# A change to a kernel

A Trainium2 kernel in raw Bass. Each change is traced through the code before it is run; then its result is given, and at the end why.

## The inputs

From the reference program:

~~~python
kernel_name = 'mk_gnn_preln_d4_gnn_r32_7aa908'
~~~

The reference program's inputs, by name, type and shape:

~~~text
x: float32 [1024, 128]
src: int32 [16384]
dst: int32 [16384]
edge_weight: float32 [16384]
L0_gnn_Wm1: float32 [256, 256]
L0_gnn_bm1: float32 [256]
L0_gnn_Wm2: float32 [256, 256]
L0_gnn_bm2: float32 [256]
L0_gnn_Wn1: float32 [512, 512]
L0_gnn_bn1: float32 [512]
L0_gnn_Wn2: float32 [512, 128]
L0_gnn_bn2: float32 [128]
L1_gnn_W0: float32 [128, 128]
L1_gnn_a_src0: float32 [4, 32]
L1_gnn_a_dst0: float32 [4, 32]
L1_gnn_b0: float32 [128]
L1_gnn_W1: float32 [128, 128]
L1_gnn_a_src1: float32 [4, 32]
L1_gnn_a_dst1: float32 [4, 32]
L1_gnn_b1: float32 [128]
L1_gnn_W2: float32 [128, 128]
L1_gnn_a_src2: float32 [4, 32]
L1_gnn_a_dst2: float32 [4, 32]
L1_gnn_b2: float32 [128]
L1_gnn_ln0_g: float32 [128]
L1_gnn_ln0_b: float32 [128]
L1_gnn_ln1_g: float32 [128]
L1_gnn_ln1_b: float32 [128]
L2_gnn_W: float32 [128, 128]
L2_gnn_b: float32 [128]
L3_gnn_W1: float32 [128, 128]
L3_gnn_b1: float32 [128]
L3_gnn_W2: float32 [128, 128]
L3_gnn_b2: float32 [128]
~~~

## The kernel

This version passes the check below. Parts that the changes do not touch are left out, as marked.

~~~python
from contextlib import ExitStack
import concourse.bass as bass
from concourse import mybir
from concourse.alu_op_type import AluOpType as ALU
P = 128
N, E, D = 1024, 16384, 128
NB = N // P
T = E // P
F2 = 2 * D
PAIR = 2 * P
NPAIR = E // PAIR + NB
NCH = 2 * NPAIR
NASK = NPAIR + 2
HEADS, C = 4, 32
CAP = 10
LN_EPS = 1e-5
SLOPE = 0.2
FRAC = 1.0 / 1024.0
FAR = -1e30
BANK = 512
fp32, bf16, fp16 = mybir.dt.float32, mybir.dt.bfloat16, mybir.dt.float16
i32, u32, i16 = mybir.dt.int32, mybir.dt.uint32, mybir.dt.int16
ACT = mybir.ActivationFunctionType
AX = mybir.AxisListType
class Chain:
    def __init__(self, eng, sem):
        self.eng, self.sem, self.count, self.base = eng, sem, 0, 0
    def __call__(self, ins):
        ins.then_inc(self.sem, 1)
        self.count += 1
        self.eng.wait_ge(self.sem, self.base + self.count)
def gnn_kernel(nc, I, out):
    ctx = ExitStack()
    with ctx:
        sems = {}
        def S(name):
            if name not in sems:
                sems[name] = ctx.enter_context(nc.semaphore(name))
            return sems[name]
        def sb(name, shape, dt=fp32):
            return ctx.enter_context(nc.sbuf_tensor(name, shape, dt))
        PS = ctx.enter_context(nc.psum_tensor("PS", [P, 8 * BANK], fp32))
        def bank(k, n=1):
            return PS[:, k * BANK:(k + n) * BANK]
        pid = sb("pid", [P, 1])
        iota = sb("iota", [P, NCH])
        iotaN = sb("iotaN", [P, N], fp16)
        ident = sb("ident", [P, P])
        before = sb("before", [P, P])
        beforeb = sb("beforeb", [P, P], bf16)
        notbefb = sb("notbefb", [P, P], bf16)
        ones = sb("ones", [P, P])
        onesb = sb("onesb", [P, P], bf16)
        x = sb("x", [P, NB, D])
        srci = sb("srci", [P, T], i32)
        dsti = sb("dsti", [P, T], i32)
        ew = sb("ew", [P, T])
        Wm1 = sb("Wm1", [P, 2, F2])
        Wm2 = sb("Wm2", [P, 2, F2])
        bm1 = sb("bm1", [P, F2])
# ... lines 61 to 64 left out
        hn = sb("hn", [P, NB, D])
# ... lines 66 to 69 left out
        hT = sb("hT", [P, N])
# ... lines 71 to 76 left out
        BT = sb("BT", [P, NB, N])
        bflat = BT[:].rearrange("p b n -> p (b n)")
        PQ = bflat[:, NB * N // 2:NB * N].rearrange("p (b t f) -> p b t f", b=NB, t=2)
        Esim = bflat[:, 0:NB * N // 2].rearrange("p (b n) -> p b n", b=NB)
        blki = sb("blki", [P, T], i32)
        blkf = sb("blkf", [P, T])
        H = sb("H", [P, NB, T])
        cs = sb("cs", [P, NB, T])
        onesT = sb("onesT", [P, NB * T], bf16)
        tot = sb("tot", [P, NB])
# ... lines 87 to 93 left out
        lo = sb("lo", [P, T])
        hi = sb("hi", [P, T])
        key = sb("key", [P, T])
        RING = 4
        m2s = sb("m2s", [P, 2, F2])
        OHlo = m2s[:].rearrange("p k f -> p (k f)").rearrange("p (r n) -> p r n", r=RING)
        KV = sb("KV", [P, RING, 2, NCH])
        tabs = sb("tabs", [P, 2 * NB + 1], i32)
        skey = sb("skey", [P, NCH], i32)
        sew = sb("sew", [P, 3, NCH])
        sew0 = sb("sew0", [P, NCH])
        sewb = sb("sewb", [P, NCH], bf16)
        ssrc = sb("ssrc", [P, NCH], i32)
        gidx = sb("gidx", [P, NASK, 4], i32)
        gsrc, sdst = gidx[:, 0:NPAIR, 0:2], gidx[:, 0:NPAIR, 2:4]
        paired = lambda t: t[:].rearrange("p (g k) -> p g k", k=2)
        srcl = sb("srcl", [P, NCH])
        dstf = sb("dstf", [P, NCH])
        valid = sb("valid", [P, NCH])
        rngp = sb("rngp", [P, 2, NCH])
        rngm = sb("rngm", [P, 2, NCH])
# ... lines 115 to 118 left out
        G = sb("G", [P, 2, 2, 2, F2])
        MS = sb("MS", [P, 2, F2])
        m1T = sb("m1T", [P, 4, P])
        OHs = sb("OHs", [P, 2, P], bf16)
# ... lines 123 to 125 left out
        OHd = sb("OHd", [P, 2, N + P], bf16)
        prod = sb("prod", [P, 2, P])
        rank = sb("rank", [P, 2])
        keepv = sb("keepv", [P, 2])
        msum = sb("msum", [P, 2, N])
        CT = sb("CT", [P, NB, N], i16)
        sqj = sb("sqj", [P, D])
        cntf = sb("cntf", [P, N])
        zeros = hn[:].rearrange("p b f -> p (b f)").bitcast(bf16)
        Ptab = nc.dram_tensor("Ptab", [N, F2], fp32, kind="Internal").ap()
        Qtab = nc.dram_tensor("Qtab", [N, F2], fp32, kind="Internal").ap()
# ... lines 137 to 142 left out
        SK = n1T[:].rearrange("p m n -> p (m n)").bitcast(bf16).rearrange("p (b n) -> p b n", b=NB)
        Wg = sb("Wg", [P, 4, D])
        WgT = sb("WgT", [P, 4, D])
        acol = sb("acol", [P, 3, 2])
        headm = sb("headm", [P, HEADS])
        Acols = sb("Acols", [P, 3, 2 * HEADS])
        EXT = D + 2 * HEADS
# ... lines 150 to 153 left out
        identb = sb("identb", [P, P], bf16)
        HX = sb("HX", [P, NB, HEADS, C + 1])
        AL = sb("AL", [P, NB, 2 * HEADS])
# ... lines 157 to 165 left out
        SKT = sb("SKT", [P, NB, N], bf16)
        TT = [H[:].rearrange("p b t -> p (b t)"), cs[:].rearrange("p b t -> p (b t)")]
        Eb = [cntf[:], hnT[:]]
        EC = [G[:, i, :, :, :].rearrange("p t k f -> p (t k f)") for i in range(2)]
        Brow = msum
        junk = [OHd[:, i, 0:N] for i in range(2)]
        OT = KV[:].rearrange("p r k c -> p (r k c)")[0:C + 1, 0:N]
        Y = hn
# ... lines 174 to 177 left out
        HP = msum[:].rearrange("p i n -> p (i n)").bitcast(bf16)[:, 0:3 * NB * (D + 1)]\
# ... lines 179 to 184 left out
        def _(eng):
# ... lines 186 to 190 left out
            eng.dma_start(Wm2[:], I["L0_gnn_Wm2"].rearrange("(k p) n -> p k n", p=P)).then_inc(S("wm_loaded"), 16)
            eng.dma_start(bm1[:], I["L0_gnn_bm1"].partition_broadcast(P)).then_inc(S("wm_loaded"), 16)
            eng.dma_start(bm2[:], I["L0_gnn_bm2"].rearrange("(a n) -> a n", a=1)).then_inc(S("wm_loaded"), 16)
            for l in range(3):
                eng.dma_start(Wg[:, l, :], I[f"L1_gnn_W{l}"]).then_inc(S("wg_loaded"), 16)
                for i, a in enumerate(("src", "dst")):
                    eng.dma_start(acol[:, l, i:i + 1], I[f"L1_gnn_a_{a}{l}"].rearrange("h (c o) -> (h c) o", o=1))\
                       .then_inc(S("wg_loaded"), 16)
                eng.dma_start(bg[:, l, :], I[f"L1_gnn_b{l}"].partition_broadcast(P)).then_inc(S("wg_loaded"), 16)
            for l in range(2):
                eng.dma_start(lng[:, l, :], I[f"L1_gnn_ln{l}_g"].partition_broadcast(P)).then_inc(S("wg_loaded"), 16)
                eng.dma_start(lnb[:, l, :], I[f"L1_gnn_ln{l}_b"].partition_broadcast(P)).then_inc(S("wg_loaded"), 16)
            eng.dma_start(Wg[:, 3, :], I["L2_gnn_W"]).then_inc(S("wg_loaded"), 16)
            eng.wait_ge(S("P_ready"), NB)
            eng.wait_ge(S("Q_ready"), NB)
            eng.dma_start(Ptab.rearrange("(b p) f -> p b f", p=P), PQ[:, :, 0, :]).then_inc(S("tables_stored"), 16)
            eng.dma_start(Qtab.rearrange("(b p) f -> p b f", p=P), PQ[:, :, 1, :]).then_inc(S("tables_stored"), 16)
            eng.wait_ge(S("tables_stored"), 32)
            eng.dma_start(Wn2[:], I["L0_gnn_Wn2"].rearrange("(k p) n -> p k n", p=P)).then_inc(S("wn_loaded"), 16)
# ... lines 210 to 225 left out
        def _(eng):
            g = nc.gpsimd
            g.iota(pid[:], pattern=[[0, 1]], base=0, channel_multiplier=1,
                   allow_small_or_imprecise_dtypes=True).then_inc(S("iotas"), 1)
            g.iota(iota[:], pattern=[[1, NCH]], base=0, channel_multiplier=0,
                   allow_small_or_imprecise_dtypes=True).then_inc(S("iotas"), 1)
            g.iota(iotaN[:], pattern=[[1, N]], base=0, channel_multiplier=0,
                   allow_small_or_imprecise_dtypes=True).then_inc(S("iotas"), 1)
            eng.wait_ge(S("spans_masked"), 1)
            g.partition_all_reduce(rngm[:].rearrange("p a c -> p (a c)"), rngp[:].rearrange("p a c -> p (a c)"),
                                   P, bass.bass_isa.ReduceOp.max).then_inc(S("spans_reduced"), 1)
            eng.wait_ge(S("tabs"), 1)
            eng.wait_ge(S("tables_stored"), 32)
            eng.wait_ge(S("sorted"), 1)
            rounds = eng.value_load(tabs[0:1, 2 * NB:2 * NB + 1], min_val=2, max_val=NASK // 2)
            def gather(i, s, first=False):
                if not first:
                    eng.wait_ge(S("msg_ready"), 2 * i - 1 + s)
                g.tensor_copy(stg[:, s, :], gidx[:, bass.ds(2 * i + s, 1), :].rearrange("p o k -> p (o k)"))\
                 .then_inc(S("stg_ready"), 1)
                eng.wait_ge(S("stg_ready"), 2 * i + s + 1)
                g.sem_inc(S("pairs_asked"), 1)
                for t, tab in ((0, Ptab), (1, Qtab)):
                    for k in range(2):
                        g.indirect_dma_start(
                            out=G[:, s, t, k, :], out_offset=None, in_=tab,
                            in_offset=bass.IndirectOffsetOnAxis(ap=stg[:, s, 2 * t + k:2 * t + k + 1], axis=0),
                        ).then_inc(S(f"slot{s}_landed"), 16)
            gather(0, 0, first=True)
            g.sem_inc(S("gathered"), 1)
            gather(0, 1, first=True)
            eng.wait_ge(S("slot0_landed"), 64)
            g.sem_inc(S("gathered"), 1)
            with eng.Fori(1, rounds) as i:
                gather(i, 0)
                eng.wait_ge(S("slot1_landed"), 64 * i)
                g.sem_inc(S("gathered"), 1)
                gather(i, 1)
                eng.wait_ge(S("slot0_landed"), 64 * i + 64)
                g.sem_inc(S("gathered"), 1)
            eng.wait_ge(S("slot1_landed"), 64 * rounds)
            g.sem_inc(S("gathered"), 1)
            eng.wait_ge(S("slot0_landed"), 64 * rounds)
            g.sem_inc(S("gathers_over"), 1)
        @block.scalar
        def _(eng):
            a = nc.scalar
            def layernorm(k):
                eng.wait_ge(S(f"{k}_var"), 1)
                a.activation(sd[:], ve[:], ACT.Sqrt).then_inc(S(f"{k}_sd"), 1)
            layernorm("ln0")
            eng.wait_ge(S("ln0_Tp"), 1)
            a.activation(hT[:], bank(0, 2), ACT.Copy).then_inc(S("ln0_hT"), 1)
            for b in range(NB):
                eng.wait_ge(S("PQ_done"), b + 1)
                a.activation(PQ[:, b, 0, :], bank(2 + b % 2)[:, 0:F2], ACT.Copy).then_inc(S("P_ready"), 1)
            for b in range(NB):
                a.activation(sqj[:], h[:, b, 0:D], ACT.Square, accum_out=ssq[:, b:b + 1]).then_inc(S("squares"), 1)
                eng.wait_ge(S("squares"), b + 1)
            a.activation(nrm[:], ssq[:], ACT.Sqrt).then_inc(S("norms"), 1)
            eng.wait_ge(S("norms_inverted"), 1)
            for b in range(NB):
                a.activation(hn[:, b, :], h[:, b, 0:D], ACT.Copy, scale=nrm[:, b:b + 1]).then_inc(S("hn_ready"), 1)
            eng.wait_ge(S("hn_Tp"), 1)
            a.activation(hnT[:], bank(0, 2), ACT.Copy).then_inc(S("hnT_ready"), 1)
            for b in range(NB):
                eng.wait_ge(S("sim_done"), b + 1)
                a.activation(Esim[:, b, :], bank(2 + b % 2), ACT.Exp).then_inc(S("esim_ready"), 1)
            for b in range(NB):
                eng.wait_ge(S("u_done"), b + 1)
                a.activation(Ur[:, b, :], bank(b % 2)[:, 0:D + 1], ACT.Copy).then_inc(S("u_ready"), 1)
            eng.wait_ge(S("WgT_done"), 1)
            a.activation(WgT[:].rearrange("p l f -> p (l f)"), bank(4), ACT.Copy).then_inc(S("WgT_ready"), 1)
            a.activation(Wx[:, :, 0:D], Wg[:, 0:3, :], ACT.Copy).then_inc(S("Wx_ready"), 1)
            eng.wait_ge(S("Wa_done"), 1)
            a.activation(Wx[:, :, D:EXT], bank(4)[:, 0:3 * 2 * HEADS].rearrange("p (l c) -> p l c", l=3), ACT.Copy)\
                .then_inc(S("Wx_ready"), 1)
            eng.wait_ge(S("tabs"), 1)
            eng.wait_ge(S("sorted"), 1)
            eng.wait_ge(S("t_done"), 1)
            a.activation(m1T[:].rearrange("p k e -> p (k e)"), bank(6), ACT.Relu).then_inc(S("m1_ready"), 1)
            def scaled_onehots(g):
                for k in range(2):
                    for j in range(3):
                        a.activation(OHe[:, k, j, :], OHs[:, k, :], ACT.Copy, scale=sew[:, j, bass.ds(2 * g + k, 1)])
                eng.wait_ge(S("pair_done"), g + 1)
                a.activation(OHs32[:], OHs[:], ACT.Copy).then_inc(S("scaled_ready"), 1)
            with eng.Fori(0, NB) as b:
                g0 = eng.value_load(tabs[0:1, bass.ds(b, 1)], min_val=0, max_val=NPAIR - 2)
# ... lines 315 to 342 left out
            def transposed(k):
                eng.wait_ge(S(f"{k}_Tp"), 1)
                a.activation(hT[:], bank(0, 2), ACT.Copy).then_inc(S(f"{k}_hT"), 1)
# ... lines 346 to 355 left out
                def sums_out(hd):
                    eng.wait_ge(S("gat_pv"), HEADS * NB * l + NB * (hd + 1))
                    if hd:
                        eng.wait_ge(S("sumsT"), HEADS * l + hd)
                    a.activation(OT, bank(6, 2)[0:C + 1, :], ACT.Copy).then_inc(S("sums"), 1)
# ... lines 361 to 388 left out
        def _(eng):
            v = nc.vector
            link = Chain(eng, S("vector_chain"))
            def link_all(send):
                for b in range(NB):
                    last = send(b)
                link(last)
            def layernorm(k, src, dst, relu=True):
                link_all(lambda b: v.bn_stats(bst[:, b, :], src[:, b, :]))
                link_all(lambda b: v.bn_aggr(bmv[:, b, :], bst[:, b, :]))
                v.tensor_scalar(ve[:], bmv[:, :, 1], LN_EPS, None, ALU.add).then_inc(S(f"{k}_var"), 1)
                eng.wait_ge(S(f"{k}_sd"), 1)
                link(v.reciprocal(rstd[:], sd[:]))
                link(v.tensor_tensor(rt[:], rstd[:], rstd[:], ALU.mult))
                link(v.tensor_tensor(rt[:], rt[:], ve[:], ALU.mult))
                link(v.tensor_scalar(rt[:], rt[:], -0.5, 1.5, ALU.mult, ALU.add))
                link(v.tensor_tensor(rstd[:], rstd[:], rt[:], ALU.mult))
                link_all(lambda b: v.tensor_scalar(dst[:, b, 0:D], src[:, b, :], bmv[:, b, 0:1], rstd[:, b:b + 1],
                                                   ALU.subtract, ALU.mult))
                if relu:
                    v.tensor_scalar(dst[:, :, 0:D], dst[:, :, 0:D], 0.0, None, ALU.max).then_inc(S(f"{k}_h"), 1)
            link(v.memset(ones[:], 1.0))
            link(v.memset(onesb[:], 1.0))
            link(v.memset(onesT[:], 1.0))
            link(v.memset(bm2p[:], 0.0))
            link(v.memset(h[:, :, D:D + 1], 1.0))
            eng.wait_ge(S("iotas"), 3)
            link(v.tensor_scalar(ident[:], iota[:, 0:P], pid[:], None, ALU.is_equal))
            link(v.tensor_scalar(before[:], iota[:, 0:P], pid[:], None, ALU.is_gt))
            link(v.tensor_copy(beforeb[:], before[:]))
            link(v.tensor_scalar(notbefb[:], iota[:, 0:P], pid[:], None, ALU.is_le))
            for hd in range(HEADS):
                link(v.memset(headm[:, hd:hd + 1], 0.0))
                link(v.memset(headm[hd * C:(hd + 1) * C, hd:hd + 1], 1.0))
            link(v.memset(HX[:, :, :, C:C + 1], 1.0))
            link(v.memset(gidx[:, NPAIR:NASK, :], 0))
            v.tensor_copy(identb[:], ident[:]).then_inc(S("consts"), 1)
            eng.wait_ge(S("x_loaded"), 16)
            layernorm("ln0", x, h)
            eng.wait_ge(S("wm_loaded"), 64)
            link(v.tensor_copy(bm2p[0:1, :], bm2[:]))
            link(v.tensor_tensor(bm2r[:], bm2[:], bm2p[0:1, :], ALU.subtract))
            link(v.tensor_copy(bm2p[32:33, :], bm2r[:]))
            link(v.tensor_copy(bm2[:], bm2p[32:33, :]))
            link(v.tensor_tensor(bm2r[:], bm2r[:], bm2[:], ALU.subtract))
            v.tensor_copy(bm2p[64:65, :], bm2r[:]).then_inc(S("bm2_parts"), 1)
            for b in range(NB):
                eng.wait_ge(S("PQ_done"), b + 1)
                v.tensor_tensor(PQ[:, b, 1, :], bank(6 + b % 2)[:, 0:F2], bm1[:], ALU.add).then_inc(S("Q_ready"), 1)
            eng.wait_ge(S("norms"), 1)
            link(v.tensor_scalar(nrm[:], nrm[:], 1e-12, None, ALU.max))
            v.reciprocal(nrm[:], nrm[:]).then_inc(S("norms_inverted"), 1)
            eng.wait_ge(S("wg_loaded"), 16 * 17)
            for l in range(3):
                for i in range(2):
                    last = v.tensor_scalar(Acols[:, l, i * HEADS:(i + 1) * HEADS], headm[:], acol[:, l, i:i + 1], None,
                                           ALU.mult)
            last.then_inc(S("Acols_ready"), 1)
            eng.wait_ge(S("edges_loaded"), 48)
            link(v.tensor_scalar(blki[:], srci[:], 7, None, ALU.arith_shift_right))
            link(v.tensor_copy(blkf[:], blki[:]))
            for b in range(NB):
                link(v.tensor_scalar(H[:, b, :], blkf[:], float(b), None, ALU.is_equal))
            link(v.tensor_tensor_scan(cs[:].rearrange("p b t -> p (b t)"), onesT[:],
                                      H[:].rearrange("p b t -> p (b t)"), 0.0, ALU.mult, ALU.add))
            link(v.tensor_copy(tot[:, 0:1], cs[:, 0, T - 1:T]))
            v.tensor_tensor(tot[:, 1:NB], cs[:, 1:NB, T - 1], cs[:, 0:NB - 1, T - 1], ALU.subtract)\
                .then_inc(S("totals"), 1)
            eng.wait_ge(S("prefixed"), 1)
            link(v.tensor_scalar(npf[:], bank(6)[:, NB:2 * NB], 1.0 / PAIR, 0.5 - 0.5 / PAIR, ALU.mult, ALU.add))
            link(v.tensor_copy(npi[:], npf[:]))
# ... lines 460 to 466 left out
            link(v.tensor_tensor(pb[:], pb[:], npf[:], ALU.subtract))
            v.tensor_copy(tabs[:, 0:NB], pb[:]).then_inc(S("tabs"), 1)
            link(v.tensor_scalar(off[:], pb[:], float(PAIR), -1.0, ALU.mult, ALU.add))
            link(v.tensor_tensor(off[:], off[:], bank(6)[:, 0:NB], ALU.add))
# ... lines 471 to 480 left out
            link(v.tensor_copy(pos[:], dsti[:]))
            link(v.scalar_tensor_tensor(key[:], key[:], float(N), pos[:], ALU.mult, ALU.add))
            link(v.tensor_scalar(key[:], key[:], 1.0, None, ALU.add))
            v.memset(bank(5), 0.0).then_inc(S("sort_zeroed"), 1)
            with eng.Fori(0, T // RING) as i:
                for u in range(RING):
                    t = RING * i + u
                    eng.wait_ge(S("sort_free"), t + 1)
                    v.tensor_scalar(OHlo[:, u, :], iota[:, 0:P], lo[:, bass.ds(t, 1)], None, ALU.is_equal)
                    v.tensor_scalar(KV[:, u, 0, :], iota[:], hi[:, bass.ds(t, 1)], key[:, bass.ds(t, 1)],
                                    ALU.is_equal, ALU.mult)
                    v.tensor_scalar(KV[:, u, 1, :], iota[:], hi[:, bass.ds(t, 1)], ew[:, bass.ds(t, 1)],
                                    ALU.is_equal, ALU.mult).then_inc(S("sort_onehots"), 1)
            eng.wait_ge(S("sort_moved"), 1)
            link(v.tensor_scalar(sew0[:], bank(5)[:, 0:NCH], -1.0, None, ALU.add))
            link(v.tensor_copy(skey[:], sew0[:]))
            link(v.tensor_scalar(valid[:], sew0[:], 0.0, None, ALU.is_ge))
            link(v.tensor_scalar(ssrc[:], skey[:], 10, None, ALU.arith_shift_right))
            link(v.tensor_scalar(sdst, paired(skey), N - 1, None, ALU.bitwise_and))
            link(v.tensor_scalar(gsrc, paired(ssrc), 0, None, ALU.max))
            link(v.tensor_copy(paired(dstf), sdst))
            link(v.tensor_scalar(ssrc[:], ssrc[:], P - 1, None, ALU.bitwise_and))
            link(v.tensor_copy(srcl[:], ssrc[:]))
            link(v.scalar_tensor_tensor(srcl[:], srcl[:], 1.0, valid[:], ALU.add, ALU.mult))
            link(v.tensor_scalar(srcl[:], srcl[:], -1.0, None, ALU.add))
            link(v.tensor_scalar(paired(skey), sdst, 7, None, ALU.arith_shift_right))
            link(v.tensor_copy(sew0[:], skey[:]))
            link(v.scalar_tensor_tensor(rngp[:, 1, :], sew0[:], 1.0, valid[:], ALU.add, ALU.mult))
            link(v.tensor_scalar(sew0[:], sew0[:], -1.0, float(NB), ALU.mult, ALU.add))
            v.tensor_tensor(rngp[:, 0, :], sew0[:], valid[:], ALU.mult).then_inc(S("spans_masked"), 1)
            eng.wait_ge(S("spans_masked"), 1)
            link(v.tensor_copy(sew0[:], bank(5)[:, NCH:2 * NCH]))
            for k in range(3):
                link(v.tensor_copy(sewb[:], sew0[:]))
                link(v.tensor_copy(sew[:, k, :], sewb[:]))
                link(v.tensor_tensor(sew0[:], sew0[:], sew[:, k, :], ALU.subtract))
            eng.wait_ge(S("u_ready"), NB)
            eng.wait_ge(S("Wx_ready"), 2)
            v.memset(hn[:], 0.0).then_inc(S("sorted"), 1)
            v.memset(bank(0, 6), 0.0).then_inc(S("acc_zeroed"), 1)
            eng.wait_ge(S("spans_reduced"), 1)
            link(v.tensor_reduce(rngf[:], rngm[:].rearrange("p a (g k) -> p a g k", k=2), AX.X, ALU.max))
            link(v.tensor_scalar(rngf[:, 1, :], rngf[:, 1, :], 1.0, -1.0, ALU.max, ALU.add))
# ... lines 524 to 534 left out
            v.scalar_tensor_tensor(rngi[:], nfrom[:], float(NB), rngf[:, 1, :], ALU.mult, ALU.add)\
                .then_inc(S("spans"), 1)
            def message(g):
                slot = g & 1
                eng.wait_ge(S("gathered"), g + 2)
                eng.wait_ge(S("t_done"), g)
                v.tensor_tensor(MS[:].rearrange("p k f -> p (k f)"),
                                G[:, bass.ds(slot, 1), 0, :, :].rearrange("p o k f -> p (o k f)"),
                                G[:, bass.ds(slot, 1), 1, :, :].rearrange("p o k f -> p (o k f)"),
                                ALU.add).then_inc(S("msg_ready"), 1)
            for k in range(2):
                last = v.tensor_scalar(OHs[:, k, :], iotaN[:, 0:P], srcl[:, k:k + 1], None, ALU.is_equal)
            last.then_inc(S("src_onehots"), 1)
            for k in range(2):
                v.tensor_scalar(OHd[:, k, 0:N], iotaN[:], dstf[:, k:k + 1], None, ALU.is_equal)
            eng.wait_ge(S("gathered"), 2)
            v.tensor_tensor(MS[:], G[:, 0, 0, :, :], G[:, 0, 1, :, :], ALU.add).then_inc(S("msg_ready"), 1)
            eng.wait_ge(S("gathered"), 3)
            eng.wait_ge(S("t_done"), 1)
            v.tensor_tensor(MS[:], G[:, 1, 0, :, :], G[:, 1, 1, :, :], ALU.add).then_inc(S("msg_ready"), 1)
            with eng.Fori(0, NB) as b:
                g0 = eng.value_load(tabs[0:1, bass.ds(b, 1)], min_val=0, max_val=NPAIR - 2)
# ... lines 557 to 630 left out
                def weighted(n):
                    eng.wait_ge(S("gat_exp"), HEADS * NB * l + n + 1)
                    if n >= 2:
                        eng.wait_ge(S("gat_pv"), HEADS * NB * l + n - 1)
                    v.scalar_tensor_tensor(EC[n % 2], Eb[n % 2], 2.0, CT[:, n % NB, :], ALU.min, ALU.mult)\
                        .then_inc(S("gat_ec"), 1)
                def divide(hd):
                    eng.wait_ge(S("sumsT"), HEADS * l + hd + 1)
                    o = bank(4)[:, 0:NB * (C + 1)].rearrange("p (b c) -> p b c", c=C + 1)
                    link(v.reciprocal(rden[:], o[:, :, C]))
                    v.tensor_tensor(Y[:, :, hd * C:(hd + 1) * C], o[:, :, 0:C],
                                    rden[:].unsqueeze(2).to_broadcast([P, NB, C]), ALU.mult)\
                        .then_inc(S("head_divided"), 1)
                    eng.wait_ge(S("head_divided"), HEADS * l + hd + 1)
# ... lines 645 to 693 left out
            eng.wait_ge(S("wsum_done"), 1)
            v.tensor_tensor(hT[:], hT[:], bank(4, 2), ALU.add).then_inc(S("wsum_ready"), 1)
            link(v.tensor_tensor(x[:], x[:], every(b32[:]), ALU.add))
            eng.wait_ge(S("y3_done"), 1)
            v.tensor_tensor(x[:], x[:], nodes(2), ALU.add).then_inc(S("x_final"), 1)
        @block.tensor
        def _(eng):
            t = nc.tensor
            def transpose_nodes(src, banks):
                for b in range(NB):
                    last = t.transpose(PS[:, banks * BANK + b * P:banks * BANK + (b + 1) * P], src[:, b, 0:D], ident[:])
                return last
            eng.wait_ge(S("consts"), 1)
            eng.wait_ge(S("ln0_h"), 1)
            transpose_nodes(h, 0).then_inc(S("ln0_Tp"), 1)
            eng.wait_ge(S("ln0_hT"), 1)
            eng.wait_ge(S("wm_loaded"), 64)
            for b in range(NB):
                if b >= 2:
                    eng.wait_ge(S("P_ready"), b - 1)
                    eng.wait_ge(S("Q_ready"), b - 1)
                t.matmul(bank(2 + b % 2)[:, 0:F2], hT[:, b * P:(b + 1) * P], Wm1[:, 0, :], start=True, stop=True)
                t.matmul(bank(6 + b % 2)[:, 0:F2], hT[:, b * P:(b + 1) * P], Wm1[:, 1, :], start=True, stop=True)\
                    .then_inc(S("PQ_done"), 1)
            eng.wait_ge(S("hn_ready"), NB)
            transpose_nodes(hn, 0).then_inc(S("hn_Tp"), 1)
            eng.wait_ge(S("hnT_ready"), 1)
            eng.wait_ge(S("P_ready"), NB)
            for b in range(NB):
                other = N // 2 * (1 - b // (NB // 2))
                if b >= 2:
                    eng.wait_ge(S("esim_ready"), b - 1)
                t.matmul(bank(2 + b % 2), hnT[:, b * P:(b + 1) * P], hnT[:, other:other + N // 2],
                         start=True, stop=True).then_inc(S("sim_done"), 1)
            eng.wait_ge(S("esim_ready"), NB)
            for b in range(NB):
                if b >= 2:
                    eng.wait_ge(S("u_ready"), b - 1)
                others = range(NB // 2, NB) if b < NB // 2 else range(NB // 2)
                for i, m in enumerate(others):
                    col = b % (NB // 2) * P
                    last = t.matmul(bank(b % 2)[:, 0:D + 1], Esim[:, m, col:col + P], h[:, m, :],
                                    start=(i == 0), stop=(i == NB // 2 - 1))
                last.then_inc(S("u_done"), 1)
            eng.wait_ge(S("wg_loaded"), 16 * 17)
            for l in range(4):
                last = t.transpose(bank(4)[:, l * D:(l + 1) * D], Wg[:, l, :], ident[:])
            last.then_inc(S("WgT_done"), 1)
            eng.wait_ge(S("WgT_ready"), 1)
            eng.wait_ge(S("Acols_ready"), 1)
            for l in range(3):
                last = t.matmul(bank(4)[:, l * 2 * HEADS:(l + 1) * 2 * HEADS], WgT[:, l, :], Acols[:, l, :],
                                start=True, stop=True)
            last.then_inc(S("Wa_done"), 1)
            eng.wait_ge(S("totals"), 1)
            eng.wait_ge(S("Q_ready"), NB)
            t.matmul(bank(6)[:, 0:NB], before[:], tot[:], start=True, stop=True)
            t.matmul(bank(6)[:, NB:2 * NB], ones[:], tot[:], start=True, stop=True).then_inc(S("prefixed"), 1)
            for u in range(RING):
                t.sem_inc(S("sort_free"), 1)
            eng.wait_ge(S("sort_zeroed"), 1)
            with eng.Fori(0, T // RING) as i:
                for u in range(RING):
                    eng.wait_ge(S("sort_onehots"), RING * i + u + 1)
                    t.matmul(bank(5)[:, 0:2 * NCH], OHlo[:, u, :], KV[:, u, :, :].rearrange("p k c -> p (k c)"),
                             start=False, stop=False, skip_group_check=True).then_inc(S("sort_free"), 1)
            eng.wait_ge(S("sort_free"), T + RING)
            t.sem_inc(S("sort_moved"), 1)
            def transposes():
                for k in range(2):
                    for f in range(2):
                        last = t.transpose(bank(6)[:, (2 * f + k) * P:(2 * f + k + 1) * P],
                                           MS[:, k, f * P:(f + 1) * P], ident[:])
                last.then_inc(S("t_done"), 1)
            def second_layer(k):
                to = bank(7)[:, k * F2:(k + 1) * F2]
                t.matmul(to, onesb[:], bm2p[:], start=True, stop=False)
                t.matmul(to, m1T[:, k, :], Wm2[:, 0, :], start=False, stop=False)
                return t.matmul(to, m1T[:, 2 + k, :], Wm2[:, 1, :], start=False, stop=True)
            def ranks(pairs):
                for region, tri, k in pairs:
                    last = t.matmul(bank(5)[:, region * P:(region + 1) * P], tri[:], OHs[:, k, :],
                                    start=False, stop=False, skip_group_check=True)
                return last
            t.sem_inc(S("pair_done"), 1)
            t.sem_inc(S("ranks_done"), 1)
            t.sem_inc(S("counts_added"), 1)
            eng.wait_ge(S("bm2_parts"), 1)
            eng.wait_ge(S("sorted"), 1)
            eng.wait_ge(S("spans"), 1)
            eng.wait_ge(S("msg_ready"), 1)
            transposes()
            with eng.Fori(0, NB) as b:
                g0 = eng.value_load(tabs[0:1, bass.ds(b, 1)], min_val=0, max_val=NPAIR - 2)
                end = eng.value_load(tabs[0:1, bass.ds(b + NB, 1)], min_val=1, max_val=NPAIR - 1)
                eng.wait_ge(S("src_onehots"), g0 + 1)
                ranks(((0, beforeb, 0), (1, onesb, 0), (1, beforeb, 1))).then_inc(S("ranks_restarted"), 1)
                with eng.Fori(g0, end) as g:
                    eng.wait_ge(S("m1_ready"), g + 1)
                    eng.wait_ge(S("msg_ready"), g + 2)
                    transposes()
                    second_layer(0)
# ... lines 796 to 901 left out
                def sums_transposed(hd):
                    eng.wait_ge(S("sums"), HEADS * l + hd + 1)
                    eng.wait_ge(S("gat_rowB"), HEADS * l + min(hd + 2, HEADS))
                    for i in range(NB):
                        last = t.transpose(bank(4)[:, i * (C + 1):(i + 1) * (C + 1)], OT[:, i * P:(i + 1) * P],
                                           ident[0:C + 1, 0:C + 1])
                    last.then_inc(S("sumsT"), 1)
# ... lines 909 to 959 left out
_INS = ["x", "src", "dst", "edge_weight", "L0_gnn_Wm1", "L0_gnn_bm1", "L0_gnn_Wm2", "L0_gnn_bm2", "L0_gnn_Wn1",
# ... lines 961 to 964 left out
def kernel(**inputs):
# ... lines 966 to 970 left out
    for name in _INS:
        a = np.ascontiguousarray(inputs[name])
        arrays[f"in_{name}"] = a
        aps[name] = nc.dram_tensor(f"in_{name}", a.shape, mybir.dt.from_np(a.dtype), kind="ExternalInput").ap()
    out = nc.dram_tensor("out_x", (N, D), fp32, kind="ExternalOutput").ap()
# ... lines 976 to 979 left out
~~~

## The check

Each version is built for the chip and then run in the instruction-level simulator with its race detector on. The run must end, and the outputs must be finite and agree with the reference within bounds. A version can fail by a data race, a semaphore race, a deadlock, NaN or inf, wrong values, a read of memory that it has not written, or a refusal by the build. The simulator fills memory that was never written with NaN and refuses most reads of bytes that still belong to an earlier tile. The race detector takes semaphore waits and drains, with what follows from them, as order. Queue order serves between TensorE's matmuls and transposes, except in the row-tile case below; on another engine it does not order a compute instruction's write after an earlier compute instruction's read, whatever the distance. It also counts as data races, when nothing orders them, two engines on one PSUM bank and 32-partition quadrant, reads included; two matmuls from different row tiles of one tiling mode into one bank and quadrant; and two Pool instructions in which different Q7 cores both read or both write the same 16 partitions, the cores being counted from each operand's start partition. A wait on an engine's compute instruction covers its earlier compute instructions. Most reads of SBUF or PSUM bytes last written under another tensor's name are refused, padding included.

## Change 1, to the kernel above

~~~diff
--- before.py
+++ after.py
@@ -102,6 +102,7 @@
         skey = sb("skey", [P, NCH], i32)
         sew = sb("sew", [P, 3, NCH])
         sew0 = sb("sew0", [P, NCH])
+        sewv = sb("sewv", [P, NCH])
         sewb = sb("sewb", [P, NCH], bf16)
         ssrc = sb("ssrc", [P, NCH], i32)
         gidx = sb("gidx", [P, NASK, 4], i32)
@@ -201,8 +202,7 @@
                 eng.dma_start(lng[:, l, :], I[f"L1_gnn_ln{l}_g"].partition_broadcast(P)).then_inc(S("wg_loaded"), 16)
                 eng.dma_start(lnb[:, l, :], I[f"L1_gnn_ln{l}_b"].partition_broadcast(P)).then_inc(S("wg_loaded"), 16)
             eng.dma_start(Wg[:, 3, :], I["L2_gnn_W"]).then_inc(S("wg_loaded"), 16)
-            eng.wait_ge(S("P_ready"), NB)
-            eng.wait_ge(S("Q_ready"), NB)
+            eng.wait_ge(S("PQ_ready"), NB)
             eng.dma_start(Ptab.rearrange("(b p) f -> p b f", p=P), PQ[:, :, 0, :]).then_inc(S("tables_stored"), 16)
             eng.dma_start(Qtab.rearrange("(b p) f -> p b f", p=P), PQ[:, :, 1, :]).then_inc(S("tables_stored"), 16)
             eng.wait_ge(S("tables_stored"), 32)
@@ -231,13 +231,12 @@
                    allow_small_or_imprecise_dtypes=True).then_inc(S("iotas"), 1)
             g.iota(iotaN[:], pattern=[[1, N]], base=0, channel_multiplier=0,
                    allow_small_or_imprecise_dtypes=True).then_inc(S("iotas"), 1)
-            eng.wait_ge(S("spans_masked"), 1)
-            g.partition_all_reduce(rngm[:].rearrange("p a c -> p (a c)"), rngp[:].rearrange("p a c -> p (a c)"),
-                                   P, bass.bass_isa.ReduceOp.max).then_inc(S("spans_reduced"), 1)
+            eng.wait_ge(S("hn_Tp"), 1)
+            g.memset(hn[:], 0.0).then_inc(S("zeros_ready"), 1)
             eng.wait_ge(S("tabs"), 1)
+            rounds = eng.value_load(tabs[0:1, 2 * NB:2 * NB + 1], min_val=2, max_val=NASK // 2)
             eng.wait_ge(S("tables_stored"), 32)
-            eng.wait_ge(S("sorted"), 1)
-            rounds = eng.value_load(tabs[0:1, 2 * NB:2 * NB + 1], min_val=2, max_val=NASK // 2)
+            eng.wait_ge(S("indices_ready"), 2)
             def gather(i, s, first=False):
                 if not first:
                     eng.wait_ge(S("msg_ready"), 2 * i - 1 + s)
@@ -253,6 +252,9 @@
                         ).then_inc(S(f"slot{s}_landed"), 16)
             gather(0, 0, first=True)
             g.sem_inc(S("gathered"), 1)
+            eng.wait_ge(S("spans_masked"), 1)
+            g.partition_all_reduce(rngm[:].rearrange("p a c -> p (a c)"), rngp[:].rearrange("p a c -> p (a c)"),
+                                   P, bass.bass_isa.ReduceOp.max).then_inc(S("spans_reduced"), 1)
             gather(0, 1, first=True)
             eng.wait_ge(S("slot0_landed"), 64)
             g.sem_inc(S("gathered"), 1)
@@ -274,15 +276,17 @@
                 eng.wait_ge(S(f"{k}_var"), 1)
                 a.activation(sd[:], ve[:], ACT.Sqrt).then_inc(S(f"{k}_sd"), 1)
             layernorm("ln0")
-            eng.wait_ge(S("ln0_Tp"), 1)
-            a.activation(hT[:], bank(0, 2), ACT.Copy).then_inc(S("ln0_hT"), 1)
-            for b in range(NB):
-                eng.wait_ge(S("PQ_done"), b + 1)
-                a.activation(PQ[:, b, 0, :], bank(2 + b % 2)[:, 0:F2], ACT.Copy).then_inc(S("P_ready"), 1)
+            eng.wait_ge(S("ln0_h"), 1)
             for b in range(NB):
                 a.activation(sqj[:], h[:, b, 0:D], ACT.Square, accum_out=ssq[:, b:b + 1]).then_inc(S("squares"), 1)
                 eng.wait_ge(S("squares"), b + 1)
             a.activation(nrm[:], ssq[:], ACT.Sqrt).then_inc(S("norms"), 1)
+            eng.wait_ge(S("ln0_Tp"), 1)
+            a.activation(hT[:], bank(0, 2), ACT.Copy).then_inc(S("ln0_hT"), 1)
+            for b in range(NB):
+                eng.wait_ge(S("PQ_done"), b + 1)
+                a.activation(PQ[:, b, :, :].rearrange("p t f -> p (t f)"), bank(2 + b % 2), ACT.Copy)\
+                    .then_inc(S("PQ_ready"), 1)
             eng.wait_ge(S("norms_inverted"), 1)
             for b in range(NB):
                 a.activation(hn[:, b, :], h[:, b, 0:D], ACT.Copy, scale=nrm[:, b:b + 1]).then_inc(S("hn_ready"), 1)
@@ -301,7 +305,7 @@
             a.activation(Wx[:, :, D:EXT], bank(4)[:, 0:3 * 2 * HEADS].rearrange("p (l c) -> p l c", l=3), ACT.Copy)\
                 .then_inc(S("Wx_ready"), 1)
             eng.wait_ge(S("tabs"), 1)
-            eng.wait_ge(S("sorted"), 1)
+            eng.wait_ge(S("weights_split"), 1)
             eng.wait_ge(S("t_done"), 1)
             a.activation(m1T[:].rearrange("p k e -> p (k e)"), bank(6), ACT.Relu).then_inc(S("m1_ready"), 1)
             def scaled_onehots(g):
@@ -412,19 +416,28 @@
             link(v.memset(onesT[:], 1.0))
             link(v.memset(bm2p[:], 0.0))
             link(v.memset(h[:, :, D:D + 1], 1.0))
-            eng.wait_ge(S("iotas"), 3)
-            link(v.tensor_scalar(ident[:], iota[:, 0:P], pid[:], None, ALU.is_equal))
-            link(v.tensor_scalar(before[:], iota[:, 0:P], pid[:], None, ALU.is_gt))
-            link(v.tensor_copy(beforeb[:], before[:]))
-            link(v.tensor_scalar(notbefb[:], iota[:, 0:P], pid[:], None, ALU.is_le))
-            for hd in range(HEADS):
-                link(v.memset(headm[:, hd:hd + 1], 0.0))
-                link(v.memset(headm[hd * C:(hd + 1) * C, hd:hd + 1], 1.0))
-            link(v.memset(HX[:, :, :, C:C + 1], 1.0))
-            link(v.memset(gidx[:, NPAIR:NASK, :], 0))
-            v.tensor_copy(identb[:], ident[:]).then_inc(S("consts"), 1)
             eng.wait_ge(S("x_loaded"), 16)
             layernorm("ln0", x, h)
+            eng.wait_ge(S("edges_loaded"), 48)
+            link(v.tensor_scalar(blki[:], srci[:], 7, None, ALU.arith_shift_right))
+            link(v.tensor_copy(blkf[:], blki[:]))
+            link_all(lambda b: v.tensor_scalar(H[:, b, :], blkf[:], float(b), None, ALU.is_equal))
+            link(v.tensor_tensor_scan(cs[:].rearrange("p b t -> p (b t)"), onesT[:],
+                                      H[:].rearrange("p b t -> p (b t)"), 0.0, ALU.mult, ALU.add))
+            link(v.tensor_copy(tot[:, 0:1], cs[:, 0, T - 1:T]))
+            v.tensor_tensor(tot[:, 1:NB], cs[:, 1:NB, T - 1], cs[:, 0:NB - 1, T - 1], ALU.subtract)\
+                .then_inc(S("totals"), 1)
+            eng.wait_ge(S("iotas"), 3)
+            v.tensor_scalar(ident[:], iota[:, 0:P], pid[:], None, ALU.is_equal)
+            link(v.tensor_scalar(before[:], iota[:, 0:P], pid[:], None, ALU.is_gt))
+            v.tensor_copy(beforeb[:], before[:])
+            v.tensor_scalar(notbefb[:], iota[:, 0:P], pid[:], None, ALU.is_le)
+            v.tensor_copy(identb[:], ident[:]).then_inc(S("consts"), 1)
+            link(v.memset(headm[:], 0.0))
+            for hd in range(HEADS):
+                v.memset(headm[hd * C:(hd + 1) * C, hd:hd + 1], 1.0)
+            v.memset(gidx[:, NPAIR:NASK, :], 0)
+            link(v.memset(HX[:, :, :, C:C + 1], 1.0))
             eng.wait_ge(S("wm_loaded"), 64)
             link(v.tensor_copy(bm2p[0:1, :], bm2[:]))
             link(v.tensor_tensor(bm2r[:], bm2[:], bm2p[0:1, :], ALU.subtract))
@@ -432,9 +445,6 @@
             link(v.tensor_copy(bm2[:], bm2p[32:33, :]))
             link(v.tensor_tensor(bm2r[:], bm2r[:], bm2[:], ALU.subtract))
             v.tensor_copy(bm2p[64:65, :], bm2r[:]).then_inc(S("bm2_parts"), 1)
-            for b in range(NB):
-                eng.wait_ge(S("PQ_done"), b + 1)
-                v.tensor_tensor(PQ[:, b, 1, :], bank(6 + b % 2)[:, 0:F2], bm1[:], ALU.add).then_inc(S("Q_ready"), 1)
             eng.wait_ge(S("norms"), 1)
             link(v.tensor_scalar(nrm[:], nrm[:], 1e-12, None, ALU.max))
             v.reciprocal(nrm[:], nrm[:]).then_inc(S("norms_inverted"), 1)
@@ -444,16 +454,6 @@
                     last = v.tensor_scalar(Acols[:, l, i * HEADS:(i + 1) * HEADS], headm[:], acol[:, l, i:i + 1], None,
                                            ALU.mult)
             last.then_inc(S("Acols_ready"), 1)
-            eng.wait_ge(S("edges_loaded"), 48)
-            link(v.tensor_scalar(blki[:], srci[:], 7, None, ALU.arith_shift_right))
-            link(v.tensor_copy(blkf[:], blki[:]))
-            for b in range(NB):
-                link(v.tensor_scalar(H[:, b, :], blkf[:], float(b), None, ALU.is_equal))
-            link(v.tensor_tensor_scan(cs[:].rearrange("p b t -> p (b t)"), onesT[:],
-                                      H[:].rearrange("p b t -> p (b t)"), 0.0, ALU.mult, ALU.add))
-            link(v.tensor_copy(tot[:, 0:1], cs[:, 0, T - 1:T]))
-            v.tensor_tensor(tot[:, 1:NB], cs[:, 1:NB, T - 1], cs[:, 0:NB - 1, T - 1], ALU.subtract)\
-                .then_inc(S("totals"), 1)
             eng.wait_ge(S("prefixed"), 1)
             link(v.tensor_scalar(npf[:], bank(6)[:, NB:2 * NB], 1.0 / PAIR, 0.5 - 0.5 / PAIR, ALU.mult, ALU.add))
             link(v.tensor_copy(npi[:], npf[:]))
@@ -481,43 +481,47 @@
             link(v.tensor_copy(pos[:], dsti[:]))
             link(v.scalar_tensor_tensor(key[:], key[:], float(N), pos[:], ALU.mult, ALU.add))
             link(v.tensor_scalar(key[:], key[:], 1.0, None, ALU.add))
-            v.memset(bank(5), 0.0).then_inc(S("sort_zeroed"), 1)
-            with eng.Fori(0, T // RING) as i:
-                for u in range(RING):
-                    t = RING * i + u
-                    eng.wait_ge(S("sort_free"), t + 1)
-                    v.tensor_scalar(OHlo[:, u, :], iota[:, 0:P], lo[:, bass.ds(t, 1)], None, ALU.is_equal)
-                    v.tensor_scalar(KV[:, u, 0, :], iota[:], hi[:, bass.ds(t, 1)], key[:, bass.ds(t, 1)],
-                                    ALU.is_equal, ALU.mult)
-                    v.tensor_scalar(KV[:, u, 1, :], iota[:], hi[:, bass.ds(t, 1)], ew[:, bass.ds(t, 1)],
-                                    ALU.is_equal, ALU.mult).then_inc(S("sort_onehots"), 1)
-            eng.wait_ge(S("sort_moved"), 1)
+            for t in range(T):
+                u = t % RING
+                if t >= RING:
+                    eng.wait_ge(S("sort_free"), t - RING + 1)
+                v.tensor_scalar(OHlo[:, u, :], iota[:, 0:P], lo[:, t:t + 1], None, ALU.is_equal)
+                v.tensor_scalar(KV[:, u, 0, :], iota[:], hi[:, t:t + 1], key[:, t:t + 1], ALU.is_equal, ALU.mult)
+                v.tensor_scalar(KV[:, u, 1, :], iota[:], hi[:, t:t + 1], ew[:, t:t + 1], ALU.is_equal, ALU.mult)\
+                    .then_inc(S("sort_onehots"), 1)
+            eng.wait_ge(S("sort_free"), T)
             link(v.tensor_scalar(sew0[:], bank(5)[:, 0:NCH], -1.0, None, ALU.add))
             link(v.tensor_copy(skey[:], sew0[:]))
-            link(v.tensor_scalar(valid[:], sew0[:], 0.0, None, ALU.is_ge))
             link(v.tensor_scalar(ssrc[:], skey[:], 10, None, ALU.arith_shift_right))
-            link(v.tensor_scalar(sdst, paired(skey), N - 1, None, ALU.bitwise_and))
-            link(v.tensor_scalar(gsrc, paired(ssrc), 0, None, ALU.max))
-            link(v.tensor_copy(paired(dstf), sdst))
-            link(v.tensor_scalar(ssrc[:], ssrc[:], P - 1, None, ALU.bitwise_and))
-            link(v.tensor_copy(srcl[:], ssrc[:]))
-            link(v.scalar_tensor_tensor(srcl[:], srcl[:], 1.0, valid[:], ALU.add, ALU.mult))
-            link(v.tensor_scalar(srcl[:], srcl[:], -1.0, None, ALU.add))
+            v.tensor_scalar(sdst, paired(skey), N - 1, None, ALU.bitwise_and).then_inc(S("indices_ready"), 1)
+            v.tensor_scalar(gsrc, paired(ssrc), 0, None, ALU.max).then_inc(S("indices_ready"), 1)
+            v.tensor_copy(sewv[:], bank(5)[:, NCH:2 * NCH]).then_inc(S("sort_read"), 1)
+            eng.wait_ge(S("indices_ready"), 2)
+            v.tensor_scalar(valid[:], sew0[:], 0.0, None, ALU.is_ge)
+            v.tensor_copy(paired(dstf), sdst)
             link(v.tensor_scalar(paired(skey), sdst, 7, None, ALU.arith_shift_right))
             link(v.tensor_copy(sew0[:], skey[:]))
             link(v.scalar_tensor_tensor(rngp[:, 1, :], sew0[:], 1.0, valid[:], ALU.add, ALU.mult))
             link(v.tensor_scalar(sew0[:], sew0[:], -1.0, float(NB), ALU.mult, ALU.add))
             v.tensor_tensor(rngp[:, 0, :], sew0[:], valid[:], ALU.mult).then_inc(S("spans_masked"), 1)
-            eng.wait_ge(S("spans_masked"), 1)
-            link(v.tensor_copy(sew0[:], bank(5)[:, NCH:2 * NCH]))
+            link(v.tensor_scalar(ssrc[:], ssrc[:], P - 1, None, ALU.bitwise_and))
+            link(v.tensor_copy(srcl[:], ssrc[:]))
+            link(v.scalar_tensor_tensor(srcl[:], srcl[:], 1.0, valid[:], ALU.add, ALU.mult))
+            link(v.tensor_scalar(srcl[:], srcl[:], -1.0, None, ALU.add))
+            for k in range(2):
+                last = v.tensor_scalar(OHs[:, k, :], iotaN[:, 0:P], srcl[:, k:k + 1], None, ALU.is_equal)
+            last.then_inc(S("src_onehots"), 1)
+            for k in range(2):
+                v.tensor_scalar(OHd[:, k, 0:N], iotaN[:], dstf[:, k:k + 1], None, ALU.is_equal)
+            eng.wait_ge(S("sort_read"), 1)
             for k in range(3):
-                link(v.tensor_copy(sewb[:], sew0[:]))
+                link(v.tensor_copy(sewb[:], sewv[:]))
                 link(v.tensor_copy(sew[:, k, :], sewb[:]))
-                link(v.tensor_tensor(sew0[:], sew0[:], sew[:, k, :], ALU.subtract))
-            eng.wait_ge(S("u_ready"), NB)
-            eng.wait_ge(S("Wx_ready"), 2)
-            v.memset(hn[:], 0.0).then_inc(S("sorted"), 1)
-            v.memset(bank(0, 6), 0.0).then_inc(S("acc_zeroed"), 1)
+                if k < 2:
+                    link(v.tensor_tensor(sewv[:], sewv[:], sew[:, k, :], ALU.subtract))
+            v.tensor_copy(rank[:], sew[:, 0, 0:2]).then_inc(S("weights_split"), 1)
+            eng.wait_ge(S("gathered"), 2)
+            v.tensor_tensor(MS[:], G[:, 0, 0, :, :], G[:, 0, 1, :, :], ALU.add).then_inc(S("msg_ready"), 1)
             eng.wait_ge(S("spans_reduced"), 1)
             link(v.tensor_reduce(rngf[:], rngm[:].rearrange("p a (g k) -> p a g k", k=2), AX.X, ALU.max))
             link(v.tensor_scalar(rngf[:, 1, :], rngf[:, 1, :], 1.0, -1.0, ALU.max, ALU.add))
@@ -542,13 +546,6 @@
                                 G[:, bass.ds(slot, 1), 0, :, :].rearrange("p o k f -> p (o k f)"),
                                 G[:, bass.ds(slot, 1), 1, :, :].rearrange("p o k f -> p (o k f)"),
                                 ALU.add).then_inc(S("msg_ready"), 1)
-            for k in range(2):
-                last = v.tensor_scalar(OHs[:, k, :], iotaN[:, 0:P], srcl[:, k:k + 1], None, ALU.is_equal)
-            last.then_inc(S("src_onehots"), 1)
-            for k in range(2):
-                v.tensor_scalar(OHd[:, k, 0:N], iotaN[:], dstf[:, k:k + 1], None, ALU.is_equal)
-            eng.wait_ge(S("gathered"), 2)
-            v.tensor_tensor(MS[:], G[:, 0, 0, :, :], G[:, 0, 1, :, :], ALU.add).then_inc(S("msg_ready"), 1)
             eng.wait_ge(S("gathered"), 3)
             eng.wait_ge(S("t_done"), 1)
             v.tensor_tensor(MS[:], G[:, 1, 0, :, :], G[:, 1, 1, :, :], ALU.add).then_inc(S("msg_ready"), 1)
@@ -704,29 +701,27 @@
                     last = t.transpose(PS[:, banks * BANK + b * P:banks * BANK + (b + 1) * P], src[:, b, 0:D], ident[:])
                 return last
             eng.wait_ge(S("consts"), 1)
+            eng.wait_ge(S("totals"), 1)
+            t.matmul(bank(6)[:, 0:NB], before[:], tot[:], start=True, stop=True)
+            t.matmul(bank(6)[:, NB:2 * NB], ones[:], tot[:], start=True, stop=True).then_inc(S("prefixed"), 1)
             eng.wait_ge(S("ln0_h"), 1)
             transpose_nodes(h, 0).then_inc(S("ln0_Tp"), 1)
             eng.wait_ge(S("ln0_hT"), 1)
             eng.wait_ge(S("wm_loaded"), 64)
             for b in range(NB):
                 if b >= 2:
-                    eng.wait_ge(S("P_ready"), b - 1)
-                    eng.wait_ge(S("Q_ready"), b - 1)
-                t.matmul(bank(2 + b % 2)[:, 0:F2], hT[:, b * P:(b + 1) * P], Wm1[:, 0, :], start=True, stop=True)
-                t.matmul(bank(6 + b % 2)[:, 0:F2], hT[:, b * P:(b + 1) * P], Wm1[:, 1, :], start=True, stop=True)\
-                    .then_inc(S("PQ_done"), 1)
-            eng.wait_ge(S("hn_ready"), NB)
-            transpose_nodes(hn, 0).then_inc(S("hn_Tp"), 1)
-            eng.wait_ge(S("hnT_ready"), 1)
-            eng.wait_ge(S("P_ready"), NB)
-            for b in range(NB):
+                    eng.wait_ge(S("PQ_ready"), b - 1)
+                to = bank(2 + b % 2)
+                t.matmul(to[:, 0:F2], hT[:, b * P:(b + 1) * P], Wm1[:, 0, :], start=True, stop=True)
+                t.matmul(to[:, F2:2 * F2], hT[:, b * P:(b + 1) * P], Wm1[:, 1, :], start=True, stop=False)
+                t.matmul(to[:, F2:2 * F2], ones[0:1, :], bm1[0:1, :], start=False, stop=True).then_inc(S("PQ_done"), 1)
+            def similar(b):
                 other = N // 2 * (1 - b // (NB // 2))
                 if b >= 2:
                     eng.wait_ge(S("esim_ready"), b - 1)
                 t.matmul(bank(2 + b % 2), hnT[:, b * P:(b + 1) * P], hnT[:, other:other + N // 2],
                          start=True, stop=True).then_inc(S("sim_done"), 1)
-            eng.wait_ge(S("esim_ready"), NB)
-            for b in range(NB):
+            def matched(b):
                 if b >= 2:
                     eng.wait_ge(S("u_ready"), b - 1)
                 others = range(NB // 2, NB) if b < NB // 2 else range(NB // 2)
@@ -735,30 +730,40 @@
                     last = t.matmul(bank(b % 2)[:, 0:D + 1], Esim[:, m, col:col + P], h[:, m, :],
                                     start=(i == 0), stop=(i == NB // 2 - 1))
                 last.then_inc(S("u_done"), 1)
-            eng.wait_ge(S("wg_loaded"), 16 * 17)
-            for l in range(4):
-                last = t.transpose(bank(4)[:, l * D:(l + 1) * D], Wg[:, l, :], ident[:])
-            last.then_inc(S("WgT_done"), 1)
-            eng.wait_ge(S("WgT_ready"), 1)
-            eng.wait_ge(S("Acols_ready"), 1)
-            for l in range(3):
-                last = t.matmul(bank(4)[:, l * 2 * HEADS:(l + 1) * 2 * HEADS], WgT[:, l, :], Acols[:, l, :],
-                                start=True, stop=True)
-            last.then_inc(S("Wa_done"), 1)
-            eng.wait_ge(S("totals"), 1)
-            eng.wait_ge(S("Q_ready"), NB)
-            t.matmul(bank(6)[:, 0:NB], before[:], tot[:], start=True, stop=True)
-            t.matmul(bank(6)[:, NB:2 * NB], ones[:], tot[:], start=True, stop=True).then_inc(S("prefixed"), 1)
-            for u in range(RING):
-                t.sem_inc(S("sort_free"), 1)
-            eng.wait_ge(S("sort_zeroed"), 1)
-            with eng.Fori(0, T // RING) as i:
-                for u in range(RING):
-                    eng.wait_ge(S("sort_onehots"), RING * i + u + 1)
-                    t.matmul(bank(5)[:, 0:2 * NCH], OHlo[:, u, :], KV[:, u, :, :].rearrange("p k c -> p (k c)"),
-                             start=False, stop=False, skip_group_check=True).then_inc(S("sort_free"), 1)
-            eng.wait_ge(S("sort_free"), T + RING)
-            t.sem_inc(S("sort_moved"), 1)
+            for i in range(T):
+                eng.wait_ge(S("sort_onehots"), i + 1)
+                t.matmul(bank(5)[:, 0:2 * NCH], OHlo[:, i % RING, :], KV[:, i % RING, :, :].rearrange("p k c -> p (k c)"),
+                         start=(i == 0), stop=(i == T - 1)).then_inc(S("sort_free"), 1)
+                if i == 8:
+                    eng.wait_ge(S("hn_ready"), NB)
+                    transpose_nodes(hn, 0).then_inc(S("hn_Tp"), 1)
+                if i == 15:
+                    eng.wait_ge(S("hnT_ready"), 1)
+                    eng.wait_ge(S("PQ_ready"), NB)
+                if 16 <= i < 48 and i % 4 == 0:
+                    similar((i - 16) // 4)
+                if i == 51:
+                    eng.wait_ge(S("esim_ready"), NB)
+                if 52 <= i < 92 and (i - 52) % 5 == 0:
+                    matched((i - 52) // 5)
+                if i == 96:
+                    eng.wait_ge(S("wg_loaded"), 16 * 17)
+                    for l in range(4):
+                        last = t.transpose(bank(4)[:, l * D:(l + 1) * D], Wg[:, l, :], ident[:])
+                    last.then_inc(S("WgT_done"), 1)
+                if i == 102:
+                    eng.wait_ge(S("WgT_ready"), 1)
+                    eng.wait_ge(S("Acols_ready"), 1)
+                    for l in range(3):
+                        last = t.matmul(bank(4)[:, l * 2 * HEADS:(l + 1) * 2 * HEADS], WgT[:, l, :], Acols[:, l, :],
+                                        start=True, stop=True)
+                    last.then_inc(S("Wa_done"), 1)
+            eng.wait_ge(S("u_ready"), NB)
+            eng.wait_ge(S("Wx_ready"), 2)
+            eng.wait_ge(S("zeros_ready"), 1)
+            eng.wait_ge(S("sort_read"), 1)
+            for k in range(6):
+                t.matmul(bank(k), zeros[:, 0:P], zeros[:, 0:BANK], start=True, stop=True)
             def transposes():
                 for k in range(2):
                     for f in range(2):
@@ -779,10 +784,9 @@
             t.sem_inc(S("ranks_done"), 1)
             t.sem_inc(S("counts_added"), 1)
             eng.wait_ge(S("bm2_parts"), 1)
-            eng.wait_ge(S("sorted"), 1)
-            eng.wait_ge(S("spans"), 1)
             eng.wait_ge(S("msg_ready"), 1)
             transposes()
+            eng.wait_ge(S("spans"), 1)
             with eng.Fori(0, NB) as b:
                 g0 = eng.value_load(tabs[0:1, bass.ds(b, 1)], min_val=0, max_val=NPAIR - 2)
                 end = eng.value_load(tabs[0:1, bass.ds(b + NB, 1)], min_val=1, max_val=NPAIR - 1)
~~~

### Trace

1. The hunks in order.
 - `sewv` [P, NCH] is added.
 - Sync waits `PQ_ready` >= NB in place of `P_ready` and `Q_ready`.
 - Pool zeroes `hn` after `hn_Tp` (`zeros_ready`). The `rounds` load moves up, `indices_ready` >= 2 replaces `sorted`, and the all-reduce moves between the two first gathers.
 - ScalarE does squares and norms before `hT`, and one 512-column copy per block fills both halves of `PQ`. It waits `weights_split` in place of `sorted`.
 - VectorE: layernorm first, then edge counts, then constants with fewer links. Q additions are dropped, the sort is unrolled, index and weight work is reordered, the OHs/OHd/MS work moves up, and the PSUM memsets go.
 - TensorE: prefix matmuls move first, PQ shares one bank and a K=1 bias matmul is added. The sort is unrolled with similarity, matching and Wg work between its trips. Six zero matmuls clear banks 0 to 5, and the `spans` wait moves after `transposes()`.

2. Edge counts and constants. `link_all` on `H` waits its last write, which covers the earlier ones, before the scan. `tot[:, 0:1]` is linked and the rest raises `totals`. `ident` is unlinked, but `link(v.tensor_scalar(before[:]...))` follows it, so `beforeb` and `identb` read finished data. `link(v.memset(headm[:], 0.0))` precedes the partial memsets, and `link(v.memset(HX...))` covers those and the `gidx` tail before `Acols` reads `headm`. The Trainium skill says a Vector read after write needs a semaphore; each such pair has one.

3. Prefix matmuls. TensorE waits `consts` and `totals`, so `before`, `ones` and `tot` are complete. Both go to bank 6, columns 0:8 and 8:16, each start=True. The second clears bits only, and nothing accumulates on the first. VectorE reads bank 6 after `prefixed`. The next bank 6 writer is `transposes()`, behind `msg_ready` >= 1, which VectorE raises after all those reads. Closed.

4. PQ. For b=0 in bank 2: columns 0:256 start and stop. Columns 256:512 start, clearing the bits of the whole bank, but the first group is already finished. Then `ones[0:1, :]` by `bm1[0:1, :]` with start=False adds where bits are set. Does the K=1 matmul race with the K=128 one as a different row tile? The rule concerns row tiles of one tiling mode, and the K=128 matmul is the full array, a different mode; queue order holds. `bm1` is loaded under `wm_loaded` >= 64 (four loads), `ones` before `consts`. b=2 reuses bank 2 after `PQ_ready` >= 1; b=7 waits 6, so block 5 was copied from bank 3. The ScalarE output is 2*256 contiguous fp32, matching 512 columns.

5. Norms. `ln0_h` orders h before Square, and each `squares` wait precedes Sqrt. VectorE reaches `norms` needing only loads and `iotas`, and ScalarE gives it before waiting `ln0_Tp`. No cycle.

6. Sort ring. t=0..3 write slots 0..3 freely. t=4 waits `sort_free` >= 1, the completion of matmul 0, which read slot 0. t=64 waits 61, matmul 60 with slot 0. t=127 waits 124, matmul 123 with slot 3. TensorE trip i waits `sort_onehots` >= i+1. The last gives 128 = T, and VectorE waits T before reading bank 5. Columns 0:288 start with start=True at i=0, so no memset is needed. All increments come from one engine.

7. Interleaved work: can it deadlock, or disturb bank 5?
 - i=8 needs `hn_ready` 8. `norms_inverted` comes before VectorE's sort, and ScalarE's PQ copies only need `PQ_done`, already issued.
 - i=15 needs `hnT_ready` and `PQ_ready` 8.
 - `similar` runs at 16,20,...,44 in banks 2 and 3; b=7 waits `esim_ready` 6.
 - `matched` runs at 52,...,87 in banks 0 and 1, after `hnT_ready`, with all Esim ready at i=51.
 - i=96 writes bank 4. i=102 needs `WgT_ready`, which ScalarE gives after eight u copies, all issued by 87, and `Acols_ready`, raised before the sort.
 - No start=True touches bank 5, and the Trainium skill limits the clear to the written bank.

8. Zero matmuls. They wait `u_ready` 8, `Wx_ready` 2, `zeros_ready` and `sort_read`, so readers of banks 0 to 5 are done. `sort_read` sits on the `sewv` copy, and a wait on it covers the earlier `sew0` read. `zeros` views `hn`, zeroed on Pool after `hn_Tp`, which itself follows the ScalarE writes. 128 by 512 outputs set every bit and store 0, so later `ranks` matmuls with start=False add onto 0. `Y = hn` comes much later.

9. Index stage on VectorE. `sdst` and `gsrc` raise `indices_ready` to 2, and VectorE waits 2 before `dstf` and before overwriting `skey`. `valid` reads `sew0`; the linked `skey` shift stands between it and the `sew0` overwrite. `rngp[:, 0, :]` is unlinked, but later `sew0` is not written again. `ssrc` is changed in place after `gsrc`'s read, covered by `indices_ready`. The `srcl` chain is linked before OHs.

10. Weight split. `sort_read` is waited before `sewb`. Each step is linked; k=2 drops only the last subtraction, whose result was unused. The `rank` copy is a carrier for `weights_split`. Could it collide with the loop's later `rank` writes? `link(v.tensor_reduce(rngf...))` covers it first. ScalarE's `sew` and first OHs reads lie behind `weights_split`.

11. Pool and gathers. `indices_ready` 2 and `tables_stored` 32 precede gather(0,0). The all-reduce needs `spans_masked`, raised without Pool's help. gather(0,1) follows, then slot 0 at 64, `gathered` 2, and the first MS. gather(1,0) waits `msg_ready` 1, slot 1 at 64 gives `gathered` 3. VectorE also needs `t_done` 1, and TensorE transposes before waiting `spans`. No cycle. The `tabs` load stays behind the `tabs` wait.

12. What did `sorted` protect beyond its own data? Esim and PQ lie in `BT`. Loop writers follow `t_done` 1, which TensorE gives after `u_ready` NB and the `Esim` matmuls; PQ's DMAs finish before any gather. VectorE's work before `t_done`, on OHs, OHd, MS, rank, weight and range buffers among others, does not touch `BT`. The two MS writes are separated by links and by `t_done`.

13. Left-out lines include the main loops and any consumer of `acc_zeroed`. No printed line waits on it. `sewv` adds 576 bytes per partition, a small growth.

14. No fault follows from the printed lines. The riskiest new access is the read of `hn` as `zeros` into banks 0 to 5, closed by `eng.wait_ge(S("zeros_ready"), 1)` and `eng.wait_ge(S("sort_read"), 1)`. The residual doubt is the K=1 bias matmul and the unseen loops. The forecast is a pass.

Verdict before the run: it passes the check (chance of passing: 85 in 100).

### Result

The version passed the check. It also gave the right result on a Trainium2 chip.

## Why change 1 passed

A near version failed with a data race:

~~~text
RaceCondition: Single-core race (core 0)
READ(gidx) without proper synchronization with prior op WRITE(gidx) which is DVE instruction #496, but this READ is only synchronized with DVE instructions through #495.
Prior Instruction I-1540 : DVE TensorScalarPtr out=[dt.int32@gidx_set:[[296, 128], [4, 72], [1, 2]]] in=[dt.int32@ssrc_set:[[144, 128], [1, 144]], 0] op0=AluOpType.max reverse0=False op1=AluOpType.bypass reverse1=False apply_transpose=False is_tensor_scalar_addr=False is_scalar_tensor_tensor=False is_tensor_tensor_scan=False negate_second_output=False  update:S[indices_ready]++1
[cut]
~~~

From that version to this one:

~~~diff
--- before.py
+++ after.py
@@ -237,5 +237,5 @@
             rounds = eng.value_load(tabs[0:1, 2 * NB:2 * NB + 1], min_val=2, max_val=NASK // 2)
             eng.wait_ge(S("tables_stored"), 32)
-            eng.wait_ge(S("indices_ready"), 1)
+            eng.wait_ge(S("indices_ready"), 2)
             def gather(i, s, first=False):
                 if not first:
~~~

The riskiest change is the early start of the gathers. Before, Pool waited for `sorted`, raised long after the linked writes of `sdst` and `gsrc`. Now those two writes carry no link, each adds 1 to `indices_ready`, and Pool then reads both column pairs of `gidx` in the `g.tensor_copy` into `stg`. `eng.wait_ge(S("indices_ready"), 2)` keeps this right: the value 2 needs the second increment, which sits on the `gsrc` write.

The near version waited for 1. Its message names I-1540, the `ALU.max` write of `gidx` from `ssrc`, as DVE #496 and says the read is synchronized only through #495. That is the value 1, given by the preceding `sdst` write. The reader is cut from the message; it is likely the Pool copy into `stg`. It could take source indices from before `gsrc` was written.

The rule comes from the message and the check's text: a wait covers the compute instruction whose increment it needs and the earlier compute instructions of that engine, not the next. The Trainium skill likewise says that engines are ordered only by semaphores. The other replaced uses of `sorted` have their own signals: `weights_split` for ScalarE, and `zeros_ready` with `sort_read` for the zero matmuls.

The trace in hindsight. The forecast was right. Step 11 decided it: `indices_ready` 2 precedes gather(0,0); step 9 placed both increments. Step 14 ranked the `zeros` read as riskiest, which is also closed.

Step 5 is false in "needing only loads and `iotas`": VectorE also waits for `ln0_sd`, which ScalarE gives first, so no cycle forms. Step 11 is false in "raised without Pool's help": `spans_masked` lies behind VectorE's wait for the 3 `iotas` increments from Pool, issued earlier on that queue.

The passing run settles for the checker step 14's doubts about the K=1 bias matmul and the unseen loops; the right result on the chip is a separate finding. Step 13 rested on left-out lines for consumers of `acc_zeroed`.

To carry over. When one late semaphore is replaced by an early one raised by two writes into one buffer, check that the consumer's wait value needs the increment on the last write it reads.
